# A change to a kernel

A Trainium2 kernel in raw Bass. Each change is traced through the code before it is run; then its result is given, and at the end why.

## The inputs

From the reference program:

~~~python
kernel_name = 'mk_decoder_preln_d1_seqx_r4_23ee3c'
~~~

The reference program's inputs, by name, type and shape:

~~~text
x: float32 [4, 512, 512]
ctx_512: float32 [4, 512, 128]
L0_attn_weight_qkv: float32 [3072, 512]
L0_attn_weight_proj: float32 [512, 2048]
L0_ffn_gate_w: float32 [8, 512]
L0_ffn_w1: float32 [8, 352, 512]
L0_ffn_w2: float32 [8, 352, 512]
L0_ffn_w3: float32 [8, 512, 352]
L0_ffn_sw1: float32 [704, 512]
L0_ffn_sw2: float32 [704, 512]
L0_ffn_sw3: float32 [512, 704]
~~~

## The kernel

This version passes the check below. Parts that the changes do not touch are left out, as marked.

~~~python
from collections import namedtuple
from contextlib import ExitStack
import concourse.bass as bass
from concourse import mybir
P = 128
ALU = mybir.AluOpType
ACT = mybir.ActivationFunctionType
AX_X = mybir.AxisListType.X
F32 = mybir.dt.float32
F32R = mybir.dt.float32r
BF16 = mybir.dt.bfloat16
BATCH, SEQ, HID = 4, 512, 512
TOK_TILES = SEQ // P
TILES = BATCH * TOK_TILES
KC = HID // P
GROUPS, QPG, D = 4, 4, 128
NPROJ = QPG + 2
EPS = 1e-5
MASKED = -3.0e38
LARGEST = 3.4028234e38
ATT_SCALE = float(D) ** -0.5
PROJ_ORDER = [QPG, QPG + 1, 0, 1, 2, 3]
UNITS = QPG * TOK_TILES
N_HEAD = BATCH * QPG
SPLIT_OUT = [9, 11, 13, 15]
EARLY_TILES = 2 * TOK_TILES
LATE_TILES = {}
for batch, steps in ((2, [(0, s) for s in (0, 2, 4, 6, 8, 10, 11, 12, 13, 14, 15)]),
                     (3, [(1, s) for s in (0, 1, 6, 8, 9, 10, 11, 12, 13, 14)] + [(2, 1)])):
    tiles = [batch * TOK_TILES + t for t in range(TOK_TILES)]
    for at, ops in zip(steps, [[("stats", tiles[0])], [("stats", tiles[1])], [("stats", tiles[2])],
                               [("stats", tiles[3]), ("gather", batch)], [("norm", batch)],
                               [("stage", tiles[0])], [("stage", tiles[1])], [("xt", tiles[0]), ("stage", tiles[2])],
                               [("xt", tiles[1]), ("stage", tiles[3])], [("xt", tiles[2])], [("xt", tiles[3])]]):
        LATE_TILES[at] = ops
class Count:
    def __init__(self, sem, start=0):
        self.sem, self.start, self.n = sem, start, 0
    def mark(self, ins):
        ins.then_inc(self.sem, 1)
        self.n += 1
        return self.start + self.n
    def seal(self, eng, ins):
        eng.wait_ge(self.sem, self.mark(ins))
def side_work(b, first, last):
    plan = {1: ["q3"], 7: ["k"], 9: ["v"], 11: ["q0"], 13: ["q1"], 15: ["vt", "q2"]}
    if b == BATCH - 2 and last:
        plan[14], plan[15] = ["q2"], ["vt", "q3"]
    if b == BATCH - 1 and last:
        plan = {18: ["y0"]}
    if b > 0 or not first:
        plan[3], plan[4], plan[5] = ["y0"], ["y1", "y2"], ["y3"]
    return plan
FIRST_TURNS = [("k", 0), ("q", 0), ("q", 1), ("m", 0)]
S_FIRST = 30
START_CHAINS = {(2, 6): [("moments",)], (2, 8): [("roots",)], (3, 1): [("queries",)]}
START_END = {(3, 1): [("first_t", "k", 0)], (3, 2): [("first_t", "q", 0)], (3, 4): [("first_t", "q", 1)],
             (3, 14): [("first_t", "m", 0)]}
for at, us in ((6, (0, 1)), (7, (2, 3)), (8, (4, 5)), (10, (10, 11)), (11, (12, 13)), (12, (14, 15)), (17, (28, 29))):
    START_END[3, at] = [("first_s", u) for u in us]
for at, us in ((9, (6, 7)), (13, (16, 17)), (17, (20, 21))):
# ... lines 62 to 68 stand in the diff
        plan = side_work(b, first, last)
        for s in range(UNITS + (3 if b == BATCH - 1 and last else 0)):
            score, done = b * UNITS + s + 1, b * UNITS + s - 1
            if s < UNITS and score < BATCH * UNITS + (not last):
                ops.append(("score", score))
            if b == 0 and s in SPLIT_OUT:
                ops.append(("split_out", SPLIT_OUT.index(s)))
            if b == BATCH - 1 and 2 <= s < 2 + NPROJ and not last:
                ops.append(("split_in", s - 2))
            ops += [("chain", c, b if (c, s) == ("q3", 1) else (b + 1) % BATCH) for c in plan.get(s, []) if c[0] != "y"]
            ops += [("out", int(c[1]), b if s > UNITS else b - 1) for c in plan.get(s, []) if c[0] == "y"]
            ops += LATE_TILES.get((b, s), []) if first else []
            ops += START_CHAINS.get((b, s), []) if last else []
            if s <= UNITS + 1 and done % TOK_TILES == 0 and (done >= TOK_TILES or not first):
                ops.append(("pv", done // TOK_TILES - 1))
            if s <= UNITS and (done >= 0 or not first):
                ops.append(("turn", done))
            ops += START_END.get((b, s), []) if last else []
    return ops
PROLOGUE = [(0, ()), (1, ()), (2, ()), (3, range(4, EARLY_TILES)), (4, ())]
N_PRE = len(PROLOGUE)
def is_chain(op):
    return op[0] in ("out", "xt") or (op[0] == "chain" and op[1] != "vt")
def is_turn(op):
    return op[0] == "turn" or (op[0] == "chain" and op[1] == "vt")
FIRST, MIDDLE, LAST = (True, False), (False, False), (False, True)
STEPS = {place: attention_steps(*place) for place in (FIRST, MIDDLE, LAST)}
N_CHAIN = sum(map(is_chain, STEPS[MIDDLE]))
N_TURN = sum(map(is_turn, STEPS[MIDDLE]))
LAST_CHAINS = sum(map(is_chain, STEPS[LAST]))
N_UNIT, N_QKV, N_SPLIT = BATCH * UNITS, BATCH * NPROJ, NPROJ + QPG
assert N_CHAIN % 2 == 0 and N_TURN % 2 == 0 and N_HEAD % 2 == 0
N_LATE = TILES - EARLY_TILES
def walk(place):
    c, t, k = (TOK_TILES - N_LATE, 1, 0) if place == FIRST else (0, 0, 0)
    for op in STEPS[place]:
        yield op, c, t, k
        c += is_chain(op)
        t += is_turn(op)
        k += is_chain(op) and op[0] == "chain"
def chains_done(g, c):
    return N_PRE - TOK_TILES + N_LATE + N_CHAIN * g + c + 1
# ... lines 111 to 139 left out
    tiles = slice(first, first + n)
    eng.wait_ge(count.sem, count.start + count.n)
    count.mark(eng.memset(st["nt"][:, tiles], 0.0))
    for t in range(first, first + n):
        ready = count.mark(eng.bn_aggr(st["mv"][:, t, :], st["stats"][:, t, :]))
    eng.wait_ge(count.sem, ready)
    eng.tensor_scalar(st["ve"][:, tiles], st["mv"][:, tiles, 1], EPS, None, ALU.add).then_inc(s_var, 1)
def roots(eng, count, st, first, n, s_pow, pow_value):
    tiles = slice(first, first + n)
    ve, rstd, nt = st["ve"][:, tiles], st["rstd"][:, tiles], st["nt"][:, tiles]
    eng.wait_ge(s_pow, pow_value)
    count.seal(eng, eng.tensor_tensor(nt, rstd, rstd, ALU.mult))
    count.seal(eng, eng.tensor_tensor(nt, nt, ve, ALU.mult))
    count.seal(eng, eng.tensor_scalar(nt, nt, -0.5, 1.5, ALU.mult, ALU.add))
    count.seal(eng, eng.tensor_tensor(rstd, rstd, nt, ALU.mult))
KV, XG, XD = 8, 4, 16
X_SCALE = XD ** -0.5
SLOT = 64
QUERY_AT = [(2, 6), (3, 1), (3, 4), (4, 0)]
X_PART, X_ROWS = 3 * XD, 3 * XD + 2
ITEMS = BATCH * KV
S_UNITS = XG * TOK_TILES
VW = 32
def turns_in(m, k):
    if k == 2 and m + 1 < ITEMS:
        return [("m", m + 1)]
    if k == 4 and m % 2 == 0 and m + 4 < ITEMS:
        return [("q", m // 2 + 2)]
    if k == 4 and m % KV == 1 and m + KV < ITEMS:
        return [("k", m // KV + 1)]
    if k == 6 and m >= 2:
        return [("o", m - 2)]
    return []
END = ITEMS - 1
EARLY_FFN = {(END - 1, 3): [("both", 0)], (END - 1, 5): [("both", 1)], (END, 1): [("both", 2)],
             (END, 3): [("row", t) for t in range(TOK_TILES)],
             (END + 1, 1): [("x", 0)], (END + 1, 3): [("x_low", 0), ("g", 0)]}
def cross_steps(m):
    ops = []
    for k in range(8):
        at = S_FIRST + S_UNITS * m + 2 * k
        units = [("s", n) for n in (at, at + 1) if n < S_UNITS * ITEMS]
        ops += units[0:1]
# ... lines 183 to 190 stand in the diff
        ops += [("f",) + op for op in EARLY_FFN.get((m, k), [])]
        ops.append(("end", k))
    return ops
X_TURNS = FIRST_TURNS + [op[1:] for item in range(ITEMS + 2) for op in cross_steps(item) if op[0] == "t"]
def taken(kind, n):
    return sum(what != "o" for what, _ in X_TURNS[:X_TURNS.index((kind, n)) + 1])
def score_of(u):
    return u // 8 * 2 + u % 2, u % 8 // 2
def block_of(n):
    return n // 8 * 2 + n % 2, n // 2 % TOK_TILES, n ^ 1
def half_of(h, rows):
    return slice(h % 2 * SLOT, h % 2 * SLOT + rows)
EXPERTS, WIDE, SHARED = 8, 352, 704
ROWS = EXPERTS * WIDE + SHARED
PAIR = 2 * P
N_PAIR = 2 * (-(-ROWS // (2 * PAIR)))
ROWS_PAD = N_PAIR * PAIR
KINDS = EXPERTS + 1
PARTS = 3 * KINDS
TOP = 2
N_ROUTED = (TOP * BATCH * SEQ - EXPERTS) // P + EXPERTS
N_SMALL = EXPERTS + 1
N_BIG = (N_ROUTED - N_SMALL) // 2
assert 2 * N_BIG + N_SMALL == N_ROUTED
N_SLOT = N_BIG + N_SMALL
BIG = 2 * P
SORTED = N_ROUTED * P
THRESHOLDS = BATCH * SEQ // BIG
WC = 3
ROWS_LAST = WIDE - 2 * P
TAIL_TILES = 5
HEAD_TILES = TILES - TAIL_TILES
N_Y = HEAD_TILES + N_ROUTED + TAIL_TILES
RING = 3
Y_RING = 4
SMALL_AT = [(2 * i + 1) * N_SLOT // (2 * N_SMALL) for i in range(N_SMALL)]
BIG_AT = [s for s in range(N_SLOT) if s not in SMALL_AT]
COLUMN = {s: n for n, s in enumerate(BIG_AT + SMALL_AT)}
Step = namedtuple("Step", "x load y opens closes")
def ffn_steps():
    steps = [Step(t, n, t, n == 0, n == 1) for n in range(2) for t in range(2)]
    for t in range(2, HEAD_TILES):
        steps += [Step(t, n, t, n == 0, n == 1) for n in range(2)]
    x = HEAD_TILES
    for s in range(N_SLOT):
        for _ in range(2 if COLUMN[s] < N_BIG else 1):
            steps.append(Step(x, 2 + s, x, True, True))
# ... lines 238 to 273 left out
def build(nc, x, ctx_in, w_qkv_t, w_proj_t, gate_t, w1_t, w2_t, w3_t, kinds, out):
# ... lines 275 to 280 left out
    w_v = w_qkv_t.rearrange("(c p) (g n) -> g p c n", p=P, g=GROUPS)
    wo_v = w_proj_t.rearrange("(g h p) n -> g p h n", p=P, g=GROUPS)
    with ExitStack() as whole:
# ... lines 284 to 287 left out
        ps = whole.enter_context(nc.psum_tensor("ps", [P, 8, 512], F32))
# ... lines 289 to 322 left out
        s_res = sem("s_res")
# ... lines 324 to 333 left out
        s_ta = sem("s_ta")
# ... lines 335 to 351 left out
        s_st = sem("s_st")
        s_xe = sem("s_xe")
# ... lines 354 to 391 left out
        XST, XS, XO, XT = 0, 3, 6, 7
# ... lines 393 to 399 left out
        xh = sba("xh", [P, KC, BATCH * SEQ], F32R)
        with ExitStack() as come:
            staged = come.enter_context(nc.sbuf_tensor("staged", [P, KC, BATCH * SEQ], F32))
        xl = sba("xl", [P, KC, BATCH * SEQ], F32R)
        wh = sba("wh", [P, KC, NPROJ * P], F32R)
        woh = sba("woh", [P, QPG, HID], F32R)
        with ExitStack() as come:
            w_raw = come.enter_context(nc.sbuf_tensor("w_raw", [P, KC, NPROJ * P], F32))
            wo_raw = come.enter_context(nc.sbuf_tensor("wo_raw", [P, QPG, HID], F32))
        wl = sba("wl", [P, KC, NPROJ * P], F32R)
        wol = sba("wol", [P, QPG, HID], F32R)
        qh = sba("qh", [P, QPG, SEQ], F32R)
        ql = sba("ql", [P, QPG, SEQ], F32R)
        kh = sba("kh", [P, 2, SEQ], F32R)
        kl = sba("kl", [P, 2, SEQ], F32R)
        v_t = sba("v_t", [P, SEQ])
        vh = sba("vh", [P, 2, TOK_TILES, D], F32R)
        vl = sba("vl", [P, 2, TOK_TILES, D], F32R)
        pth = sba("pth", [P, 4 * TOK_TILES - 3, P], F32R)
        ptl = sba("ptl", [P, 4 * TOK_TILES - 3, P], F32R)
        probs_all = sba("probs", [P, TOK_TILES * (TOK_TILES + 1) // 2 * P])
        probs = [probs_all[:, i * (i + 1) // 2 * P:(i + 1) * (i + 2) // 2 * P] for i in range(TOK_TILES)]
        ah = sba("ah", [P, QPG, SEQ], F32R)
        al = sba("al", [P, QPG, SEQ], F32R)
        mask = sba("mask", [P, SEQ])
        nmax = sba("nmax", [P, 4])
        rsum = sba("rsum", [P, 4])
        rinv = sba("rinv", [P, 4])
        pa.close()
        pb = ExitStack()
        def sbb(name, shape, dt=F32):
            return pb.enter_context(nc.sbuf_tensor(name, shape, dt))
        xn = sbb("xn", [P, TOK_TILES, HID])
        ctx_s = sbb("ctx_s", [P, TOK_TILES, KV * XD])
        ctx_p = sbb("ctx_p", [P, TOK_TILES, KV * XD])
        vx = sbb("vx", [P, 2, KV, TOK_TILES, VW])
        k_raw = sbb("k_raw", [P, SEQ])
        k_hi = sbb("k_hi", [P, SEQ])
        k_lo = sbb("k_lo", [P, SEQ])
        q_raw = sbb("q_raw", [P, SEQ])
        q_hi = sbb("q_hi", [P, SEQ])
        q_lo = sbb("q_lo", [P, SEQ])
        xmax = sbb("xmax", [P, 2, 2, 2, TOK_TILES])
        xm = sbb("xm", [P, 2, 2, 2, 2 * TOK_TILES])
        m_t = sbb("m_t", [P, 2, P])
        k3 = sbb("k3", [P, KV, SEQ])
        q3 = sbb("q3", [P, 4, 2, SEQ])
        o_t = sbb("o_t", [P, 2, SEQ])
        xp_odd = sbb("xp_odd", [P, XG, TOK_TILES, SEQ])
        xrec = sbb("xrec", [P, TOK_TILES * XG])
        xo = sbb("xo", [P, 2, TOK_TILES * XG, XD])
        sbb("to_wol_end", [P, 144])
        xp_even = sbb("xp_even", [P, XG, TOK_TILES, SEQ])
        xp = [xp_even, xp_odd]
        pb.close()
        pc = ExitStack()
        def sbc(name, shape, dt=F32):
            return pc.enter_context(nc.sbuf_tensor(name, shape, dt))
        def block_of_weights(n):
            w12h, w3h = sbc(f"w12h{n}", [P, KC, 2, WIDE], F32R), sbc(f"w3h{n}", [P, WC, HID], F32R)
            with ExitStack() as come:
                w12_raw = come.enter_context(nc.sbuf_tensor(f"w12_raw{n}", [P, KC, 2, WIDE], F32))
                w3_raw = come.enter_context(nc.sbuf_tensor(f"w3_raw{n}", [P, WC, HID], F32))
            w12l, w3l = sbc(f"w12l{n}", [P, KC, 2, WIDE], F32R), sbc(f"w3l{n}", [P, WC, HID], F32R)
            return w12_raw, w3_raw, w12h, w12l, w3h, w3l
        pd = ExitStack()
        fn_all = pd.enter_context(nc.sbuf_tensor("fn_all", [P, TILES, HID], F32))
        pd.close()
        weights_2 = block_of_weights(2)
        x_h = sbc("x_h", [P, 2, KC, P], F32R)
        x_l = sbc("x_l", [P, 2, KC, P], F32R)
        xg = sbc("xg", [P, 2, KC, P])
        y_s = sbc("y_s", [P, Y_RING, HID])
        fn = sbc("fn", [P, TAIL_TILES, HID])
        mixed = sbc("mixed", [P, 8, HID])
        hid = sbc("hid", [P, 2, WIDE])
        hh = sbc("hh", [P, 2, WC, P], F32R)
        hl = sbc("hl", [P, 2, WC, P], F32R)
        logit = sbc("logit", [P, TILES, EXPERTS])
        gprob = sbc("gprob", [P, TILES, EXPERTS])
        ghit = sbc("ghit", [P, TILES, EXPERTS])
        gpos = sbc("gpos", [P, TILES, EXPERTS])
        gmax = sbc("gmax", [P, TILES])
        gkey = sbc("gkey", [P, TILES])
        share = sbc("share", [P, TOP, TILES])
        pick = sbc("pick", [P, TOP, TILES, EXPERTS])
        chosen = sbc("chosen", [P, TILES, EXPERTS], BF16)
        place_f = sbc("place_f", [P, TOP, TILES])
        place = sbc("place", [P, TOP, TILES], mybir.dt.int32)
        total = sbc("total", [P, EXPERTS])
        counts_e = sbc("counts_e", [P, 2, EXPERTS])
        ends = sbc("ends", [P, 2, EXPERTS])
        begins = sbc("begins", [P, 2, EXPERTS])
        limit = sbc("limit", [P, EXPERTS])
        shift = sbc("shift", [P, EXPERTS])
        grid = sbc("grid", [P, 2, EXPERTS, EXPERTS])
        grid_s = sbc("grid_s", [P, N_SLOT, EXPERTS])
        grid_b = sbc("grid_b", [P, N_SMALL, EXPERTS])
        slot_f = sbc("slot_f", [P, N_SLOT])
# ... lines 499 to 510 left out
        sbc("behind", [P, 3 * SEQ + 160])
# ... lines 512 to 519 left out
        k_way = nc.dram_tensor("k_way", (2, X_PART, KV, SEQ), F32).ap()
        q_way = nc.dram_tensor("q_way", (2, X_PART, 2 * XG, SEQ), F32).ap()
        m_way = nc.dram_tensor("m_way", (2, 2, 2, 2, SEQ), F32).ap()
        block = whole.enter_context(nc.Block())
        @block.sync
        def _(sp):
# ... lines 526 to 531 left out
            for g in range(GROUPS - 1):
                for n in range(NPROJ):
                    sp.wait_ge(s_g, chains_done(g, last_use(n)))
                    sp.dma_start(w_raw[:, :, columns(n)], w_v[g + 1][:, :, columns(n)]).then_inc(s_wp[n], 16)
                sp.wait_ge(s_g, chains_done(g + 1, TOK_TILES))
                sp.dma_start(wo_raw[:, :, :], wo_v[g + 1]).then_inc(s_wo, 16)
            sp.wait_ge(s_q, N_QKV * GROUPS)
# ... lines 539 to 569 left out
            def take_queries(m):
# ... lines 571 to 573 left out
                for side in range(2):
                    at = m % 2 * XG + side
                    sp.dma_start(q3[side * SLOT:side * SLOT + X_PART, m % 4, :, :],
                                 q_way[m // 2 % 2, :, at:at + 3:2, :]).then_inc(s_xq3[m % 4], 16)
            def move_maxima(m):
                sp.wait_ge(s_ta, taken("m", m))
# ... lines 580 to 589 left out
            for side in range(2):
                sp.dma_start(k3[side * SLOT + X_PART:side * SLOT + X_ROWS, :, :],
                             q3[0:2, 0, 0:1, :].to_broadcast([2, KV, SEQ])).then_inc(s_one, 16)
# ... lines 593 to 637 left out
            for m in range(ITEMS):
# ... lines 639 to 646 left out
                for kind, n in turns_in(m, 4):
                    if kind == "q":
# ... lines 649 to 698 left out
        def _(pool):
# ... lines 700 to 706 left out
            pool.affine_select(out=mask[:, SEQ - P:], in_=mask[:, SEQ - P:], compare_op=ALU.is_ge, fill=MASKED, base=0,
# ... lines 708 to 715 left out
            pool.wait_ge(s_q, N_QKV * GROUPS)
            one = ones[:, :]
            pool.tensor_tensor(q3[0:2, 0, 0, :].bitcast(F32R), one[0:2].to_broadcast([2, SEQ]), one[0:2].to_broadcast([2, SEQ]), ALU.mult)\
                .then_inc(s_pc, 1)
            def both_parts(raw, hi, lo, s_hi, s_lo, n):
                pool.tensor_tensor(hi[:, :].bitcast(F32R), raw[:, :], one.to_broadcast([P, SEQ]), ALU.mult).then_inc(s_hi, 1)
                pool.wait_ge(s_hi, n + 1)
                pool.tensor_tensor(lo[:, :].bitcast(F32R), raw[:, :], hi[:, :], ALU.subtract).then_inc(s_lo, 1)
            def split_keys(b):
                pool.wait_ge(s_ta, taken("k", b))
# ... lines 726 to 728 left out
            def split_queries(a):
                pool.wait_ge(s_ta, taken("q", a))
# ... lines 731 to 766 left out
            def add_result(n):
                pool.wait_ge(s_od, n + 1)
                at = n % KV * XG * XD
                dst = res[:, :, :].rearrange("p (b t) c -> p b t c", b=BATCH)[:, n // KV, :, at:at + XG * XD]
# ... lines 771 to 779 left out
            def cross(m):
                b, kv = m // KV, m % KV
                if m == KV:
                    pool.wait_ge(s_res, GROUPS * TILES + 1)
# ... lines 784 to 794 left out
                for kind, n in turns_in(m, 4):
                    if kind == "q":
# ... lines 797 to 847 left out
        def _(pe):
# ... lines 849 to 859 left out
            def project(piece, b, bank, low_of=None):
                toks = slice(b * SEQ, (b + 1) * SEQ)
# ... lines 862 to 894 left out
            def chain_taken(g, place, c):
# ... lines 896 to 898 left out
                elif before[0][0][0] == "out":
                    i, b = before[0][0][1:]
                    pe.wait_ge(s_res, TILES * g + b * TOK_TILES + i + 2)
# ... lines 902 to 907 left out
            def turn_up(kind, n):
                if kind == "k":
                    pe.wait_ge(s_cp, n + 1)
                    for i in range(TOK_TILES):
                        ins = turned(pe, ps[:, XT, i * P:(i + 1) * P],
                                     ctx_p[:, i, :], ident[:, :])
                elif kind == "q":
                    pe.wait_ge(s_xn2, TOK_TILES * (n // (KV // 2) + 1))
                    at = n % (KV // 2) * P
                    for i in range(TOK_TILES):
                        ins = turned(pe, ps[:, XT, i * P:(i + 1) * P],
                                     xn[:, i, at:at + P], ident[:, :])
                else:
                    pe.wait_ge(s_ml, n + 1)
                    ins = turned(pe, ps[0:32, XT, 0:P], xm[:, n % 2].rearrange("p s l h -> p (s l h)"), ident[:, :])
                ins.then_inc({"k": s_kt, "q": s_qt, "m": s_mt}[kind], 1)
# ... lines 924 to 932 left out
            def first_score(u, g, place, c):
# ... lines 934 to 939 left out
                if u == 1:
                    pe.wait_ge(s_ta, taken("q", 1))
                if u == 21:
                    pe.wait_ge(s_ta, taken("m", 0))
                score(u, first_bank(u))
            def output(i, bank):
                toks = slice(i * P, (i + 1) * P)
                products(pe, ps[:, bank, :],
                         [(a[:, h, toks], w[:, h, :])
                          for a, w in ((ah, woh), (ah, wol), (al, woh)) for h in range(QPG)]).then_inc(s_g, 1)
            def group(g, place):
                for op, c, t, k in walk(place):
                    if op[0] == "first_t":
# ... lines 953 to 956 left out
                        if op != ("first_t",) + FIRST_TURNS[0]:
                            pe.wait_ge(s_ta, taken(*op[1:]) - 1)
# ... lines 959 to 981 left out
                                                p[:, 4 * j:3 * j + TOK_TILES, :].rearrange("p i n -> p (i n)"),
                                                start=(j == TOK_TILES - 1 and (v, p) == (vh, pth)), stop=True,
                                                skip_group_check=True)
                            if j == TOK_TILES // 2 and place == LAST:
                                for u in START_MID.get(op[1], ()):
                                    first_score(u, g, place, c)
                        pv.then_inc(s_pv, 1)
                    elif op[0] == "out":
                        i, b = op[1:]
                        if i == 0:
                            pe.wait_ge(s_al, N_HEAD * g + QPG * (b + 1))
                            pe.wait_ge(s_wl, N_SPLIT * g + (N_SPLIT if b >= 0 else 0))
                            if place == LAST and b == BATCH - 1:
                                pe.wait_ge(s_xmax, LATE_FIRST)
                        chain_taken(g, place, c)
                        if place == LAST and b == BATCH - 2 and c % 2:
                            pe.wait_ge(s_ta, taken("q", int(i == TOK_TILES - 1)))
                        output(i, XO if place == LAST and b == BATCH - 1 else G_BANK + c % 2)
                    elif op[0] == "xt":
                        pe.wait_ge(s_xn, op[1] + 1)
                        chain_taken(g, place, c)
                        for j in range(KC):
                            ins = turned(pe, ps[:, G_BANK + c % 2, j * P:(j + 1) * P],
                                         staged[:, j, op[1] * P:(op[1] + 1) * P], ident[:, :])
                        ins.then_inc(s_g, 1)
                    elif is_chain(op):
                        n = piece_of(op[1])
                        if place == FIRST and op[1] == "k" and op[2] >= EARLY_TILES // TOK_TILES:
                            pe.wait_ge(s_xl, TOK_TILES * (op[2] + 1))
                        if op[2] == 0:
                            pe.wait_ge(s_wl, N_SPLIT * g + (NPROJ if op[1] == "q3" else N_SPLIT + n + 1))
                        chain_taken(g, place, c)
                        project(n, op[2], c % 2)
                    elif op[0] == "chain":
                        pe.wait_ge(s_q, N_PRE + N_QKV * g + k - 1)
                        pe.wait_ge(s_tl, turns_done(g, t) - 1)
                        turn_v((1 + t) % 2)
            group(0, FIRST)
            for g in range(1, GROUPS - 1):
                group(g, MIDDLE)
            group(GROUPS - 1, LAST)
            def cross(m):
                for op in cross_steps(m):
# ... lines 1025 to 1030 stand in the diff
                            pe.wait_ge(s_ta, taken(*X_TURNS[at - 1]))
                        if kind != "o":
                            turn_up(kind, n)
                        else:
                            pe.wait_ge(s_oe, n + 1)
                            for i in range(TOK_TILES):
                                ins = turned(pe, ps[:, XT, i * P:(i + 1) * P], o_t[:, n % 2, i * P:(i + 1) * P],
                                             ident[:, :])
# ... lines 1039 to 1045 stand in the diff
                        score(u, XS + u % 3)
                    elif op[0] == "st":
                        h, t, n = block_of(op[1])
                        if n == 0:
                            pe.wait_ge(s_m3[m % 2], 32 * (m // 2 + 1))
                        n += S_UNITS * m
                        if n >= 3:
                            pe.wait_ge(s_xe, n - 2)
                        rows = half_of(h, X_ROWS)
                        pe.matmul(ps[:, XST + n % 3, :], k3[rows, m % KV, t * P:(t + 1) * P].bitcast(F32R),
                                  q3[rows, m % 4, h // 2, :].bitcast(F32R), start=True, stop=True).then_inc(s_st, 1)
                    elif op[:2] == ("f", "g"):
                        turn_for_logits(op[2])
                    elif op[:2] == ("f", "x"):
                        turn_x(op[2])
                    elif op[0] == "pv":
                        j, n = op[1], m - 1
# ... lines 1063 to 1069 stand in the diff
                        for h in range(XG):
                            ins = pe.matmul(ps[VW * h:VW * (h + 1), XO, :], vx[:, n // KV % 2, n % KV, j, :],
                                            xp[n % 2][:, h, j, :], start=(j == 0), stop=(j == TOK_TILES - 1),
                                            tile_position=(0, VW * h))
                        if j == TOK_TILES - 1:
                            ins.then_inc(s_xpv, 1)
            def bank_of_turn(kind, n):
                at = TURNS.index((kind, n))
                if at == 0:
                    pe.wait_ge(s_xmax, S_UNITS * ITEMS)
                if at >= 2:
                    before, m = TURNS[at - 2]
                    pe.wait_ge(s_gh if before == "g" else s_fl, m + 1)
                return TURN + at % 2
            def turn_row(bank, src):
                for c in range(KC):
                    ins = turned(pe, ps[:, bank, c * P:(c + 1) * P], src[:, c * P:(c + 1) * P], ident[:, :])
                return ins
            def turn_for_logits(t):
                pe.wait_ge(s_fn, t + 1)
                turn_row(bank_of_turn("g", t), fn_all[:, t, :]).then_inc(s_gt, 1)
            def turn_x(n):
                bank = bank_of_turn("x", n)
                if routed(n) is not None:
                    q = routed(n)
                    pe.wait_ge(s_xr[q % 4], 16 * (q // 4) + 16)
                    src = mixed[:, q % 4, :]
                elif n < HEAD_TILES:
                    pe.wait_ge(s_fn, n + 1)
                    src = fn_all[:, n, :]
                else:
                    pe.wait_ge(s_fn, TILES + TAIL_TILES)
                    src = fn[:, tile_of(n) - HEAD_TILES, :]
                turn_row(bank, src).then_inc(s_ft, 1)
            def logits(t):
                pe.wait_ge(s_gh, t + 1)
                if t == 0:
                    pe.wait_ge(s_gw, 16)
                for c in range(KC):
                    ins = pe.matmul(gate_ps[:, t, :], xg[:, t % 2, c, :], gate_s[:, c, :], start=(c == 0), stop=True,
                                    skip_group_check=True)
                ins.then_inc(s_lg, 1)
            def ranks():
                pe.wait_ge(s_pick, 1)
                every = chosen[:, :, :].rearrange("p t e -> p (t e)")
                pe.matmul(rank_ps[:, 0:EXPERTS * TILES], before_t[:, :], every, start=True, stop=True)
                for n in range(1, TILES + 1):
                    ins = pe.matmul(rank_ps[:, EXPERTS * n:], ones_b[:, :], every[:, 0:EXPERTS * (TILES + 1 - n)],
                                    start=False, stop=True, skip_group_check=True)
# ... lines 1119 to 1145 left out
            def results(i):
# ... lines 1147 to 1155 left out
                for a, w in ((hh, w3h), (hh, w3l), (hl, w3h)):
                    for k in range(WC):
                        rows = P if k + 1 < WC else ROWS_LAST
                        pairs.append((a[0:rows, i % 2, k, :], w[buf][0:rows, k, :]))
# ... lines 1160 to 1188 left out
        def _(act):
# ... lines 1190 to 1210 left out
            def exponentials(g, u):
                w = (u % TOK_TILES + 1) * P
                act.wait_ge(s_max, N_UNIT * g + u + 1)
                act.activation(probs[u % 4][:, 0:w], probs[u % 4][:, 0:w], ACT.Exp, scale=-1.0,
# ... lines 1215 to 1230 left out
            def take_turned(kind, n):
                act.wait_ge({"k": s_kt, "q": s_qt, "m": s_mt}[kind], n + 1)
                if kind == "m":
                    if n >= 2:
                        act.wait_ge(s_ms, 16 * (n - 1))
                    act.copy(m_t[0:32, n % 2, :], ps[0:32, XT, 0:P]).then_inc(s_ta, 1)
                else:
                    if n:
                        act.wait_ge({"k": s_xkl, "q": s_xql}[kind], n)
                    act.copy({"k": k_raw, "q": q_raw}[kind][:, :], ps[:, XT, :]).then_inc(s_ta, 1)
            def group(g, place):
                for op, c, t, k in walk(place):
                    if op[0] == "first_t":
                        take_turned(op[1], op[2])
                    elif op[0] == "score":
                        exponentials(g, op[1])
                    elif op[0] == "split_out":
                        if op[1] == 0:
                            act.wait_ge(s_wo, 16 * g + 16)
                        act.copy(woh[:, op[1], :], wo_raw[:, op[1], :]).then_inc(s_wh, 1)
                    elif op[0] == "split_in":
                        split_in(op[1], 16 * g + 32)
                    elif op[0] == "turn":
                        i = op[1] % TOK_TILES
                        act.wait_ge(s_t, turns_done(g, t))
                        act.copy(pth[:, i:4 * i + 1:3, :],
                                 ps[:, T_BANK + (1 + t) % 2, 0:(i + 1) * P].rearrange("p (j n) -> p j n", n=P))\
                           .then_inc(s_te, 1)
                    elif op[0] == "pv":
                        act.wait_ge(s_pv, N_HEAD * g + op[1] + 1)
                        act.copy(ah[:, op[1] % QPG, :], ps[:, O_BANK + op[1] % 2, :]).then_inc(s_ah, 1)
                    elif op[0] == "xt":
                        act.wait_ge(s_g, chains_done(g, c))
                        high(op[1], G_BANK + c % 2)
                    elif op[0] == "chain" and is_chain(op):
                        act.wait_ge(s_g, chains_done(g, c))
                        take(piece_of(op[1]), op[2], c % 2).then_inc(s_q, 1)
                    elif op[0] == "chain":
                        act.wait_ge(s_t, turns_done(g, t))
                        act.copy(vh[:, op[2] % 2, :, :],
                                 ps[:, T_BANK + (1 + t) % 2, :].rearrange("p (j d) -> p j d", j=TOK_TILES))\
                           .then_inc(s_te, 1)
            group(0, FIRST)
            for g in range(1, GROUPS - 1):
                group(g, MIDDLE)
            group(GROUPS - 1, LAST)
            def cross(m):
                for op in cross_steps(m):
                    if op[0] == "st":
                        h, t, n = block_of(op[1])
                        n += S_UNITS * m
                        act.wait_ge(s_st, n + 1)
                        act.activation(xp[m % 2][:, h, t, :], ps[:, XST + n % 3, :], ACT.Exp,
                                       scale=X_SCALE).then_inc(s_xe, 1)
                    elif op[0] == "t" and op[1] != "o":
                        take_turned(op[1], op[2])
                    elif op[:2] == ("f", "g"):
                        take_for_logits(op[2])
                    elif op[:2] == ("f", "x"):
                        high_x(op[2])
                    elif op == ("pv", TOK_TILES - 1):
                        act.wait_ge(s_xpv, m)
                        act.copy(o_t[:, (m - 1) % 2, :], ps[:, XO, :]).then_inc(s_oe, 1)
            def take_for_logits(t):
                act.wait_ge(s_gt, t + 1)
                if t >= 2:
                    act.wait_ge(s_lg, t - 1)
                act.copy(xg[:, t % 2], ps[:, TURN + TURNS.index(("g", t)) % 2, :].rearrange("p (c n) -> p c n", c=KC))\
                    .then_inc(s_gh, 1)
            def high_x(n):
                act.wait_ge(s_ft, n + 1)
                if n >= 2:
                    act.wait_ge(s_h2, X_LAST[n - 2] + 1)
                act.copy(x_h[:, n % 2], ps[:, TURN + TURNS.index(("x", n)) % 2, :].rearrange("p (c n) -> p c n", c=KC))\
                    .then_inc(s_fh, 1)
            def high_w(which, load):
                buf = load % RING
                act.wait_ge(s_wd[which][buf], 16 * (load // RING) + 16)
                if which < 2:
                    act.copy(w12h[buf][:, :, which, :], w12_raw[buf][:, :, which, :])\
                        .then_inc((s_a1, s_a2)[which], 1)
                else:
                    act.copy(w3h[buf][:, :, :], w3_raw[buf][:, :, :]).then_inc(s_a3, 1)
            def silu(i):
                act.wait_ge(s_h1, i + 1)
                if i >= 2:
                    act.wait_ge(s_ht, i - 1)
                act.activation(hid[:, i % 2, :], ps[:, H1, 0:WIDE], ACT.Silu).then_inc(s_si, 1)
            def high_hidden(i):
                act.wait_ge(s_ht, i + 1)
                if i >= 2:
                    act.wait_ge(s_y, i - 1)
                act.copy(hh[:, i % 2].rearrange("p k n -> p (k n)"), ps[:, HT, 0:WC * P]).then_inc(s_hh, 1)
            def take_result(n):
                q = routed(n)
                act.wait_ge(s_y, X_LAST[n] + 1)
                if q >= Y_RING:
                    act.wait_ge(s_ys[q % Y_RING], 16 * (q // Y_RING))
# ... lines 1329 to 1331 left out
            for i in range(N_FFN):
# ... lines 1333 to 1350 left out
                if i == PICK_STEP:
                    act.wait_ge(s_lb, 1)
                    act.activation(gprob[:, :, :], logit[:, :, :], ACT.Exp).then_inc(s_la, 1)
            high_hidden(N_FFN - 1)
        @block.vector
        def _(dve):
            dve.nop().then_inc(s_res, 1)
# ... lines 1358 to 1399 left out
            def maxima(g, u):
                w = (u % TOK_TILES + 1) * P
                dve.wait_ge(s_s, N_UNIT * g + u + 1)
                dve.tensor_tensor_reduce(probs[u % 4][:, 0:w], ps[:, S_BANK + u % 2, 0:w], mask[:, SEQ - w:],
# ... lines 1404 to 1431 left out
            def query(b, t):
                at = "p (a d j) -> p a j d"
                dve.tensor_scalar(xn[:, t, :].rearrange(at, d=XD, j=2 * XG),
                                  res_b[:, b, t, :].rearrange("p (a j d) -> p a j d", d=XD, j=2 * XG), mv[:, t, 0:1],
# ... lines 1436 to 1457 left out
            def last_turns(place):
                turns = []
                for op, c, t, k in walk(place):
                    if op[0] == "score":
                        turns = []
                    if op[0] == "turn":
                        turns.append((op, t))
                return turns
            def output(tile, bank, ready):
                dve.wait_ge(s_g, ready)
                dve.tensor_tensor(res[:, tile, :], ps[:, bank, :], res[:, tile, :], ALU.add).then_inc(s_res, 1)
            def group(g, place, base):
# ... lines 1470 to 1473 left out
                for op, c, t, k in walk(place):
                    if op[0] == "moments":
                        dve.wait_ge(s_res, TILES * g + TOK_TILES + 1)
# ... lines 1477 to 1479 left out
                    elif op[0] == "queries":
                        dve.wait_ge(s_q, N_QKV * GROUPS)
# ... lines 1482 to 1513 left out
                    if op[0] == "turn":
                        lag.append((op, t))
# ... lines 1516 to 1532 left out
                    elif op[0] == "out":
                        late_out = place == LAST and op[2] == BATCH - 1
                        output(op[2] % BATCH * TOK_TILES + op[1], XO if late_out else G_BANK + c % 2, chains_done(g, c))
                if place == LAST:
                    for turn in lag:
                        low_turned(g, *turn)
                return count.n
            base = count.n
            used = group(0, FIRST, base)
            base += used - N_UNIT
            for g in range(1, GROUPS - 1):
                used = group(g, MIDDLE, N_UNIT * g + base)
            assert used == N_UNIT
            used = group(GROUPS - 1, LAST, N_UNIT * (GROUPS - 1) + base)
            count = Count(s_dve, N_UNIT * (GROUPS - 1) + base + used)
            def norm_piece(b, kv, k):
                if b == BATCH - 1:
                    if 2 <= kv < 5 and k % 2:
                        if k == 1:
                            dve.wait_ge(s_to, KV * (kv - 1))
                        tile_moments(dve, count, res_b[:, kv - 2], norm, (kv - 2) * TOK_TILES, k // 2)
                    if 3 <= kv < 6 and k == 0:
                        gather_moments(dve, count, norm, (kv - 3) * TOK_TILES, TOK_TILES, s_var)
                    if 5 <= kv and k == 0:
                        roots(dve, count, norm, (kv - 5) * TOK_TILES, TOK_TILES, s_pow, 2 * BATCH + kv - 4)
                    return
                if b == 0 and kv == 0 and k % 2:
                    tile_moments(dve, count, res_b[:, 1], norm, 0, k // 2)
                if kv >= TOK_TILES and k == 3 and b + 2 < BATCH:
                    tile_moments(dve, count, res_b[:, b + 2], norm, 0, kv - TOK_TILES)
                if (kv, k) == (1, 0):
                    gather_moments(dve, count, norm, 0, TOK_TILES, s_var)
                if (kv, k) == (2, 0):
                    roots(dve, count, norm, 0, TOK_TILES, s_pow, BATCH + 2 + b)
                if (kv, k) in QUERY_AT:
                    t = QUERY_AT.index((kv, k))
                    if t == 0:
                        dve.wait_ge(s_qt, KV // 2 * (b + 1))
                    query(b + 1, t)
            def divide(n, ready):
                dve.wait_ge(s_dve, ready)
                if n >= 2:
                    dve.wait_ge(s_to, n - 1)
                o = ps[:, XT, :].rearrange("p (g d) -> p g d", d=VW)
                dve.tensor_tensor(xo[:, n % 2], o[:, :, 0:XD],
                                  xrec[:, :].unsqueeze(2).to_broadcast([P, TOK_TILES * XG, XD]), ALU.mult)\
                    .then_inc(s_od, 1)
            def cross(m):
# ... lines 1581 to 1587 stand in the diff
                        divide(*pending)
                        pending = None
                    if op[:2] == ("f", "both"):
                        first_w(op[2])
                    elif op[:2] == ("f", "row"):
                        early_row(op[2])
                    elif op[:2] == ("f", "x_low"):
                        low_x(op[2])
                    if op[0] == "end" and m < ITEMS:
                        norm_piece(m // KV, m % KV, op[1])
                    if op[:2] == ("t", "o"):
                        n = op[2]
                        dve.wait_ge(s_ot, n + 1)
                        o = ps[:, XT, :].rearrange("p (g d) -> p g d", d=VW)
                        pending = n, count.mark(dve.reciprocal(xrec[:, :], o[:, :, XD]))
            def normal_row(dst, t):
                normal(dst, t).then_inc(s_fn, 1)
            def early_row(t):
                if t == 0:
                    dve.wait_ge(s_qt, KV // 2 * BATCH)
                normal_row(fn_all[:, t, :], t)
            def low_x(n):
                dve.wait_ge(s_fh, n + 1)
                dve.tensor_tensor(x_l[:, n % 2], ps[:, TURN + TURNS.index(("x", n)) % 2, :].rearrange("p (c n) -> p c n", c=KC),
                                  x_h[:, n % 2].bitcast(F32), ALU.subtract).then_inc(s_fl, 1)
            def low_w(which, load):
                buf = load % RING
                dve.wait_ge((s_a1, s_a2, s_a3)[which], load + 1)
                if which < 2:
                    lo, hi, raw = w12l[buf][:, :, which, :], w12h[buf][:, :, which, :], w12_raw[buf][:, :, which, :]
                else:
                    lo, hi, raw = w3l[buf][:, :, :], w3h[buf][:, :, :], w3_raw[buf][:, :, :]
                dve.tensor_tensor(lo, raw, hi.bitcast(F32), ALU.subtract).then_inc((s_b1, s_b2, s_b3)[which], 1)
            def first_w(which):
                dve.wait_ge(s_wd[which][0], 16)
                if which < 2:
                    dve.tensor_copy(w12h[0][:, :, which, :], w12_raw[0][:, :, which, :])\
                        .then_inc((s_a1, s_a2)[which], 1)
                else:
                    dve.tensor_copy(w3h[0][:, :, :], w3_raw[0][:, :, :]).then_inc(s_a3, 1)
                low_w(which, 0)
            def gated(i):
                dve.wait_ge(s_h2, i + 1)
# ... lines 1631 to 1760 left out
def kernel(x, ctx_512, L0_attn_weight_qkv, L0_attn_weight_proj, L0_ffn_gate_w, L0_ffn_w1, L0_ffn_w2, L0_ffn_w3,
# ... lines 1762 to 1789 left out
    args = [nc.dram_tensor(f"in_{n}", a.shape, mybir.dt.from_np(a.dtype), kind="ExternalInput").ap()
            for n, a in arrays.items()]
    out = nc.dram_tensor("out", (BATCH, SEQ, HID), F32, kind="ExternalOutput").ap()
# ... lines 1793 to 1795 left out
~~~

## The check

Each version is built for the chip and then run in the instruction-level simulator with its race detector on. The run must end, and the outputs must be finite and agree with the reference within bounds. A version can fail by a data race, a semaphore race, a deadlock, NaN or inf, wrong values, a read of memory that it has not written, or a refusal by the build. The simulator fills memory that was never written with NaN and refuses most reads of bytes that still belong to an earlier tile. The race detector takes semaphore waits and drains, with what follows from them, as order. Queue order serves between TensorE's matmuls and transposes, except in the row-tile case below; on another engine it does not order a compute instruction's write after an earlier compute instruction's read, whatever the distance. It also counts as data races, when nothing orders them, two engines on one PSUM bank and 32-partition quadrant, reads included; two matmuls from different row tiles of one tiling mode into one bank and quadrant; and two Pool instructions in which different Q7 cores both read or both write the same 16 partitions, the cores being counted from each operand's start partition. A wait on an engine's compute instruction covers its earlier compute instructions. Most reads of SBUF or PSUM bytes last written under another tensor's name are refused, padding included.

## Change 1, to the kernel above

~~~diff
--- before.py
+++ after.py
@@ -62,7 +62,7 @@
     START_CHAINS[3, at] = [("first_s", u) for u in us]
 START_MID = {N_HEAD - 3: (8, 9), N_HEAD - 2: (18, 19), N_HEAD - 1: (22, 23, 24, 25, 26, 27)}
 LATE_FIRST, LAST_FIRST = 24, 28
-ITEM_OUTS = {1: 1, 3: 2, 5: 3}
+ITEM_OUTS = {(0, 3): 1, (1, 0): 2, (1, 6): 3}
 def attention_steps(first, last):
     ops = []
     for b in range(BATCH):
@@ -183,8 +183,8 @@
         if m < ITEMS:
             ops += [("st", 2 * k + 1), ("st", 2 * k)]
         ops += units[1:]
-        if m == 0 and k in ITEM_OUTS:
-            ops.append(("out", ITEM_OUTS[k]))
+        if (m, k) in ITEM_OUTS:
+            ops.append(("out", ITEM_OUTS[m, k]))
         ops += [("t",) + turn for turn in turns_in(m, k)]
         if 1 <= m <= ITEMS and k % 2:
             ops.append(("pv", k // 2))
@@ -1025,6 +1025,8 @@
                     if op[0] == "t":
                         kind, n = op[1:]
                         at = X_TURNS.index((kind, n))
+                        if (kind, n) in (("m", 2), ("m", 3)):
+                            pe.wait_ge(s_res, GROUPS * TILES + n - 2)
                         if X_TURNS[at - 1][0] == "o":
                             pe.wait_ge(s_od, X_TURNS[at - 1][1] + 1)
                         else:
@@ -1039,7 +1041,11 @@
                             ins.then_inc(s_ot, 1)
                     elif op[0] == "out":
                         pe.wait_ge(s_res, GROUPS * TILES - TOK_TILES + op[1] + 1)
-                        output(op[1], XO)
+                        if op[1] == 2:
+                            pe.wait_ge(s_ta, taken("q", 2))
+                        elif op[1] == 3:
+                            pe.wait_ge(s_ta, taken("k", 1))
+                        output(op[1], XO if m == 0 else XT)
                     elif op[0] == "s":
                         u = op[1]
                         pe.wait_ge(s_xmax, max(S_FIRST, u - 2))
@@ -1063,7 +1069,7 @@
                         if j == 0:
                             pe.wait_ge(s_vx, n // KV + 1)
                             if n == 0:
-                                pe.wait_ge(s_res, GROUPS * TILES + 1)
+                                pe.wait_ge(s_res, GROUPS * TILES - 1)
                             else:
                                 pe.wait_ge(s_oe, n)
                         pe.wait_ge(s_xe, S_UNITS * m - 2 * (TOK_TILES - 1 - j))
@@ -1581,7 +1587,8 @@
                 pending = None
                 for op in cross_steps(m):
                     if op[0] == "out":
-                        output(TILES - TOK_TILES + op[1], XO, chains_done(GROUPS - 1, LAST_CHAINS - 1 + op[1]))
+                        output(TILES - TOK_TILES + op[1], XO if m == 0 else XT,
+                               chains_done(GROUPS - 1, LAST_CHAINS - 1 + op[1]))
                     if op[0] == "s":
                         maximum(op[1], XS + op[1] % 3)
                     if op[0] in ("s", "end") and pending is not None:
~~~

### Trace

1. The hunks, in order.
 - `ITEM_OUTS` is rekeyed: out 1 at item 0, k=3; out 2 at item 1, k=0; out 3 at item 1, k=6.
 - `cross_steps` emits the outs by `(m, k)`, after both `s` units and both `st` units of that k and before the turn.
 - PE, turns `("m", 2)` and `("m", 3)`: a new wait on `s_res` before bank XT is written.
 - PE, `out`: new waits on `s_ta` for outs 2 and 3; the bank is XO (6) for item 0, else XT (7).
 - PE, `pv` of item 0: the `s_res` threshold falls from `GROUPS * TILES + 1` to `GROUPS * TILES - 1`.
 - DVE, `out`: the same bank choice. The outs read ah, al, woh and wol.

2. Values of `s_res`. `dve.nop()` gives 1, and each output adds 1. With GROUPS * TILES = 64, out 0 of the last batch gives 62, out 1 gives 63, out 2 gives 64 and out 3 gives 65. The PE waits `GROUPS * TILES - TOK_TILES + op[1] + 1` are 62, 63 and 64, so each out waits for DVE's reading of the previous one. The `s_g` counts keep their order, because the three outs still follow one another on PE and DVE.

3. Is bank XO free for pv of item 0? That pv first comes in item 1, k=1, and out 1 is the last user of XO. `pe.wait_ge(s_res, GROUPS * TILES - 1)` waits for 63, which is DVE's add of out 1. Closed.

4. Is bank XT shared safely? `turns_in` gives item 0: m1 (k=2), q2 (k=4); item 1: m2 (k=2), k1 (k=4); item 2: m3 (k=2), q3, o0. X_TURNS begins k0, q0, q1, m0, m1, q2, m2, k1.
 - Out 2 at (1,0) waits for `taken("q", 2)` = 6, the ACT copy of q2.
 - m2 at (1,2) waits for `s_res` 64, the DVE read of out 2.
 - Out 3 at (1,6) waits for `taken("k", 1)` = 8.
 - m3 at (2,2) waits for 65, the read of out 3.
 The bank hand-over is ordered in both directions.

5. Can these waits lock? At (1,0) PE needs the ACT copy of q2, which stands at (0,4) in the ACT order and needs PE work already issued plus `s_xql` 2. Pool's part of that lies in lines left out; m2 needed the same count two sub-steps later already. DVE meets out 2 at the same place in the list as PE. No cycle shows in the printed lines.

6. Do the outs' SBUF operands still exist in item 1? The pb buffers are allocated after `pa.close()`, so they lie over the pa buffers. Offsets in bytes per partition, from the common base:
 - pa: xh 0-32768, xl to 65536, wh to 77824, woh 77824-86016, wl to 98304, wol 98304-106496, then qh from 106496. ah starts at 159744.
 - pb: xn to 8192, ctx_s to 10240, ctx_p to 12288, vx to 20480, the six k/q buffers to 32768, xmax to 32896, xm to 33152, m_t to 34176, k3 to 50560, q3 to 66944, o_t to 71040, xp_odd 71040-103808, xrec to 103872, xo to 105920, the pad `to_wol_end` of 576 bytes to 106496, xp_even from 106496.
 The pad ends exactly at the end of wol, which confirms the common base. So xp_even lies clear of woh and wol, but xp_odd covers all of woh and the first 5504 bytes of wol.

7. Who writes xp_odd, and when? ACT runs `act.activation(xp[m % 2][:, h, t, :], ...)`, so item 1 writes xp_odd. Block (h, t) starts at 71040 + (4h + t) * 2048. At k=0 the first unit is `("st", 1)`: `block_of(1)` gives h=1, t=0, block 4, bytes 79232-81280. Those bytes are the tail of woh's head 0 and the front of head 1.

8. What orders that write against out 2? PE issues st 17 (16 + 1), st 16, the second score, and only then out 2. ACT waits with `act.wait_ge(s_st, n + 1)`, n = 17. `s_st` is raised once per st in PE order, pairs swapped; the 18th increment belongs to st 16, the second of the pair. It too precedes out 2 on PE, so this wait covers nothing of out 2. From the other side, out 2 waits for `s_res` 63 and `s_ta` 6. q2's copy stands at (0,4) on ACT, before the exponential of unit 17. The PE wait before st 17 is `s_xe` >= 15, which does not reach that exponential either. ACT's write to 79232-81280 and out 2's reads of `woh[:, 0, :]` and `woh[:, 1, :]` therefore have no order in either direction.

9. Did the earlier placement rest on this same overlay? With all outs in item 0, ACT's exponentials wrote only xp_even during them. Item 1's exponentials waited on `s_st` from matmuls after out 3 on PE, and a wait on an engine's compute instruction covers its earlier compute instructions. Moving outs 2 and 3 removes that order.

10. Out 3 at (1,6) is worse. By then the st waits on `s_xe` (n - 2) have forced unit 17's exponential to finish. Its reads of woh are ordered after the write, but the bytes then belong to xp_odd: a refused read, or exponentials used as weights. This happens on every schedule, but later.

11. Which shows first at out 2? PE's own ring keeps it at most about three units ahead of ACT. When st 17 is let through on 15 exponentials, ACT may still have earlier ones to do. Out 2 has 12 products: ah by woh, ah by wol, al by woh. The Trainium skill's ScalarE page gives about 0.83 ns per element plus a fixed cost for an ACTIVATE, hence over half a microsecond per exponential. The write thus probably falls amid out 2, after the first woh reads. If ACT were early, the read would be unordered as well as of foreign bytes.

12. Other places: the res tiles 13 to 15 are read for moments only from item 13, after DVE waits on later instructions of its own. Pool's wait for 65 at item 8 still holds. o_t covers only dead wh bytes; xrec and xo are first written in item 2 or later, with `s_ot` from a PE turn that follows out 3.

13. Weighing: semaphores and PSUM banks are handed over correctly. The fault lies in SBUF: woh under xp_odd. The first meeting is ACT's exponential of item 1, unit 1, against out 2's matmuls, unordered: a data race. The refused read at out 3 comes behind it; a refused read already at out 2 is the lesser possibility. The forecast is a data race.

Verdict before the run: it fails with a data race (chance of passing: 3 in 100).

### Result

The version failed with a data race.

~~~text
RaceCondition: Single-core race (core 0)
WRITE(xp_odd) without proper synchronization with prior op READ(woh) which is PE instruction #4285, but this WRITE is only synchronized with PE instructions through #4282.
Prior Instruction I-8177 :  PE Matmult wait:S[s_ta]>=6 out=[dt.float32@ps_set+3584:[[4096, 128], [1, 512]]] in=[dt.float32r@woh_set:[[2048, 128], [1, 512]], dt.float32r@ah_set+256:[[2048, 128], [1, 128]]] start_tensor_calc=True stop_tensor_calc=False tile_size=(128, 128) tile_position=(0, 0) 
Current Instruction I-16444 : ACT Activation wait:S[s_st]>=17 out=[dt.float32@xp_odd_set+2048:[[8192, 128], [1, 512]]] in=[dt.float32@ps_set+512:[[4096, 128], [1, 512]], 0, 0.25, 0] func=ActivationFunctionType.Exp  update:S[s_xe]++1
~~~

## Trying a fix

Step 8 found it: `s_st` >= 17 lets ACT write `xp_odd` after PE #4282, before out 2's `woh` read #4285, which waits only for `s_ta` >= 6. Step 10's out 3 shares the slip. Both outs must precede item 1's scores; XT can still hold them.

~~~diff
--- before.py
+++ after.py
@@ -63,5 +63,5 @@
 START_MID = {N_HEAD - 3: (8, 9), N_HEAD - 2: (18, 19), N_HEAD - 1: (22, 23, 24, 25, 26, 27)}
 LATE_FIRST, LAST_FIRST = 24, 28
-ITEM_OUTS = {(0, 3): 1, (1, 0): 2, (1, 6): 3}
+ITEM_OUTS = {(0, 3): 1, (0, 5): 2, (0, 7): 3}
 def attention_steps(first, last):
     ops = []
@@ -1026,6 +1026,6 @@
                         kind, n = op[1:]
                         at = X_TURNS.index((kind, n))
-                        if (kind, n) in (("m", 2), ("m", 3)):
-                            pe.wait_ge(s_res, GROUPS * TILES + n - 2)
+                        if (kind, n) == ("m", 2):
+                            pe.wait_ge(s_res, GROUPS * TILES + 1)
                         if X_TURNS[at - 1][0] == "o":
                             pe.wait_ge(s_od, X_TURNS[at - 1][1] + 1)
@@ -1044,7 +1044,5 @@
                         if op[1] == 2:
                             pe.wait_ge(s_ta, taken("q", 2))
-                        elif op[1] == 3:
-                            pe.wait_ge(s_ta, taken("k", 1))
-                        output(op[1], XO if m == 0 else XT)
+                        output(op[1], XO if op[1] == 1 else XT)
                     elif op[0] == "s":
                         u = op[1]
@@ -1588,5 +1586,5 @@
                 for op in cross_steps(m):
                     if op[0] == "out":
-                        output(TILES - TOK_TILES + op[1], XO if m == 0 else XT,
+                        output(TILES - TOK_TILES + op[1], XO if op[1] == 1 else XT,
                                chains_done(GROUPS - 1, LAST_CHAINS - 1 + op[1]))
                     if op[0] == "s":
~~~

Outs 2 and 3 now precede every item 1 score on PE, so each `s_st` wait before an `xp_odd` write covers their `woh` and `wol` reads. XT passes from q2's copy (`s_ta` 6) to out 2, through `s_res` 64 to out 3, and through 65 to m2. XO is free at 63. The earlier wait for q2 needs `s_xql` 2 from Pool, whose left-out lines leave a small deadlock risk. A pass is expected. Chance of passing: 90 in 100.

The patched version passed the check.

The pass confirms that outs 2 and 3 in item 0 end the race. It was not run on a chip. The patch cures the fault and gives up the outs in item 1, keeping later places and bank XT. "waits only for `s_ta` >= 6" is false: out 2 also waits for `s_res` 63. "must precede item 1's scores" and "now precede every item 1 score on PE" are too: item 1's `s` units precede both outs; the `st` matmuls count, and for out 2 at (1,0) a wait would serve.

## Why change 1 failed

The rule, from the check and the message: a write must be ordered after another engine's earlier read of the same bytes, by a wait or by what follows from waits. Before the change each out preceded item 1's `st` matmuls on PE, so the `s_st` waits covered those reads.

A run on a chip would be harmed: the Trainium skill's architecture page calls unsynchronised access to one memory a real hazard, and out 3 at (1, 6) would multiply exponentials (not run).

The trace in hindsight. Steps 7 and 8 decided it: the overlay, and an `s_st` wait covering nothing of out 2. Step 8 is false in "n = 17", and so in taking the 18th increment for the one that this wait needs: `block_of` returns `n ^ 1`, so n is 16 and the wait is 17, as the message prints. The 17th increment belongs to the first matmul of the pair. Its "`s_xe` >= 15", and step 11's "15 exponentials", should be 14. The conclusion stands. The byte offsets recount correctly.

Step 5 rests partly on Pool lines left out; the patched version waits for q2's copy earlier still, at (0, 5), and did not lock. Step 11's timing is an estimate. Step 10's fault at out 3 was not reached; the patched version lacks it, since out 3 at (0, 7) precedes item 1's `st` matmuls. The failing run showed no fault in step 4's bank hand-over. The patched version passed with another one, in which out 3 follows out 2 in bank XT at `s_res` 64 and m2 waits for 65.

To carry over. When a late read is moved past the point where another engine begins filling an overlaid buffer, add up both byte ranges and check whether some wait of the writer, directly or through other waits, covers the moved read. When a helper swaps indices, use its returned value for the semaphore count.
